# A change to a kernel

A Trainium2 kernel in raw Bass. Each change is traced through the code before it is run; then its result is given, and at the end why.

## The inputs

From the reference program:

~~~python
kernel_name = 'mk_vit_tower_d1_tok_img768_r4_67b490'
~~~

The reference program's inputs, by name, type and shape:

~~~text
x: float32 [64, 3, 128, 128]
L0_tok_conv_w: float32 [192, 3, 16, 16]
L0_tok_conv_b: float32 [192]
L0_tok_wq: float32 [192, 192]
L0_tok_bq: float32 [192]
L0_tok_wk: float32 [192, 192]
L0_tok_bk: float32 [192]
L0_tok_wv: float32 [192, 192]
L0_tok_bv: float32 [192]
L0_tok_wo: float32 [192, 192]
L0_tok_bo: float32 [192]
L0_attn_ln_gamma: float32 [192]
L0_attn_ln_beta: float32 [192]
L0_attn_uv_W: float32 [192, 896]
L0_attn_uv_b: float32 [896]
L0_attn_gamma_qk: float32 [2, 128]
L0_attn_beta_qk: float32 [2, 128]
L0_attn_w_rel: float32 [255]
L0_attn_o_W: float32 [384, 192]
L0_attn_o_b: float32 [192]
L0_ffn_Wr: float32 [8, 192]
L0_ffn_W1: float32 [8, 768, 192]
L0_ffn_b1: float32 [8, 768]
L0_ffn_W2: float32 [8, 192, 768]
L0_ffn_b2: float32 [8, 192]
L0_ffn_sW1: float32 [768, 192]
L0_ffn_sb1: float32 [768]
L0_ffn_sW2: float32 [192, 768]
L0_ffn_sb2: float32 [192]
~~~

## The kernel

This version passes the check below. Parts that the changes do not touch are left out, as marked.

~~~python
from contextlib import ExitStack
import concourse.bass as bass
from concourse import mybir
F32 = mybir.dt.float32
F32R = mybir.dt.float32r
I32 = mybir.dt.int32
U32 = mybir.dt.uint32
ALU = mybir.AluOpType
ACT = mybir.ActivationFunctionType
AX = mybir.AxisListType
P = 128
B, CH, IMG, PATCH = 64, 3, 128, 16
EMB, HEADS = 192, 12
L = (IMG // PATCH) ** 2
T = B * L
HD = EMB // HEADS
PAIRS = HEADS // 2
GT = 512
G = T // GT
# ... lines 20 to 25 stand in the diff
E_GAU, S_GAU = 384, 128
EC = E_GAU // P
NE, TOPK = 8, 2
HID = 4 * EMB
HK = HID // P
SLOT = 2 * P
SLOTS = (T * TOPK) // SLOT + NE - 1
ROW = EMB + 2
# ... lines 34 to 37 left out
HT, HS = GT // 2, SUB // 2
QUARTERS = 4
QT = NT // QUARTERS
def declare(nc):
    shapes = dict(
        patches=[G, P, KP, GT], w_conv=[P, KP, EMB], b_conv=[P, 2], w_qkv=[P, 3, 3 * EMB],
        head_mask=[P, 2], w_o=[HC + 1, 2, EMB], w_uv=[P, 3, WUV], ln_gamma=[P, 3], ln_beta=[P, 2, REST],
        qk_gain=[P, 2, 2], qk_shift=[P, 2, 2], rope=[P, 2, L], rel_bias=[P, P], w_gau=[P, EC, EMB],
        b_gau=[1, EMB], w_route=[P, 2, NE], w1=[NE, P, 3, HID], w2=[P, NE, HK, EMB], b2=[1, NE * EMB],
        ws1=[P, 3, HID], ws2=[P, HK, EMB], bs2=[1, EMB], consts=[P, 2 * P + NE + SLOTS + 1],
    )
    d = {k: nc.dram_tensor(k, s, F32, kind="ExternalInput").ap() for k, s in shapes.items()}
    d["pad_rows"] = nc.dram_tensor("pad_rows", [SLOT, ROW], F32, kind="ExternalInput").ap()
    d["token_ids"] = nc.dram_tensor("token_ids", [P, NT], F32, kind="ExternalInput").ap()
# ... lines 52 to 54 left out
    d["slot_rows"] = nc.dram_tensor("slot_rows", [(SLOTS + 1) * SLOT, ROW], F32, kind="Internal").ap()
    return d
def least(eng, sem, n):
    if not isinstance(n, int) or n > 0:
        eng.wait_ge(sem, n)
def apart(eng, passed):
    eng.sem_inc(passed, 1)
class Packed:
    def __init__(self, sb, name, cols):
        self.hi = sb(name + "_hi", [P, cols], F32R)
        self.lo = sb(name + "_lo", [P, cols], F32R)
        self.both = sb(name + "_both", [P, cols], F32R)
        self.rest = sb(name + "_rest", [REST, cols], F32R)
    def weights(self, cols):
        return [t[:, cols] for t in (self.hi, self.lo, self.hi, self.both, self.rest)]
    def activations(self, cols):
        return [t[:, cols] for t in (self.hi, self.hi, self.lo, self.both, self.rest)]
# ... lines 72 to 75 left out
def round_weights(act, w, raw, done):
    act.activation(w.hi[:], raw[0], ACT.Copy).then_inc(done, 1)
    act.activation(w.both[:], raw[1], ACT.Copy).then_inc(done, 1)
    act.activation(w.rest[:], raw[2][0:REST], ACT.Copy).then_inc(done, 1)
def rest_of_weights(dve, w, raw, rounded, done):
    dve.wait_ge(rounded, 1)
    dve.tensor_tensor(w.lo[:], raw[0], w.hi[:].bitcast(F32), ALU.subtract).then_inc(done, 1)
    dve.wait_ge(rounded, 3)
    dve.tensor_tensor(w.rest[0:TAIL], raw[2][0:TAIL], w.rest[0:TAIL].bitcast(F32), ALU.subtract).then_inc(done, 1)
    dve.tensor_tensor(w.rest[REST - 1:REST], raw[2][REST - 1:REST], w.rest[REST - 1:REST].bitcast(F32), ALU.subtract).then_inc(done, 1)
def build_program(nc, d):
    with ExitStack() as whole:
# ... lines 88 to 117 stand in the diff
    rel_bias = sb("rel_bias_sb", [P, P])
    w_gau = sb("w_gau_sb", [P, EC, EMB])
    b_gau = sb("b_gau_sb", [P, EMB])
    w_route = sb("w_route_sb", [P, 2, NE])
    rope_tab = sb("rope_tab", [P, 3, 2, L])
    minus_half = sb("minus_half", [P, SUB])
# ... lines 124 to 130 stand in the diff
    k_a = sb("k_a", [P, 4, GT])
    k_b = sb("k_b", [P, 2, GT])
    v_ones = sb("v_ones", [P, SUB, PAIRS, 2, 2 * VH])
    row_max = sb("row_max", [P, 2, 2, PAIRS])
    probs = sb("probs", [P, 2, PAIRS, 2, L])
# ... lines 136 to 138 left out
    att_t = sb("att_t", [HC + 1, 2, 2, P])
    h1 = sb("h1", [P, SUB, EMB])
    stats1 = sb("stats1", [P, SUB, 6])
# ... lines 142 to 147 stand in the diff
    u_t = sb("u_t", [P, EC, GT])
    base = sb("base", [P, 2, GT])
    rope_1 = sb("rope_1", [P, 2, GT])
    rope_2 = sb("rope_2", [P, 2, GT])
    qk_t = sb("qk_t", [P, 2, GT])
    v_nat = sb("v_nat", [P, SUB, E_GAU])
    biased = sb("biased", [P, SUB, P])
    gated = sb("gated", [P, EC, GT])
    h2 = sb("h2", [P, SUB, EMB])
    stats2 = sb("stats2", [P, SUB, 6])
# ... lines 158 to 167 stand in the diff
    xn_turned, uv_done, gqk_done, kv_done = sem("xn_turned"), sem("uv_done"), sem("gqk_done"), sem("kv_done")
    gau_done, x3_turned, route_done, fold_done = sem("gau_done"), sem("x3_turned"), sem("route_done"), sem("fold_done")
    const_ready, fold_ready = sem("const_ready"), sem("fold_ready")
    tok_hi, tok_lo, xn_hi, xn_lo = sem("tok_hi"), sem("tok_lo"), sem("xn_hi"), sem("xn_lo")
    qkv_hi, qkv_lo, uv_hi, uv_lo = sem("qkv_hi"), sem("qkv_lo"), sem("uv_hi"), sem("uv_lo")
# ... lines 173 to 184 left out
    logits_read, coef2_step = sem("logits_read"), sem("coef2_step")
    dve_passed, pe_passed = sem("dve_passed"), sem("pe_passed")
    h2_kept, x3_kept, x3_t_kept = sem("h2_kept"), sem("x3_kept"), sem("x3_t_kept")
# ... lines 188 to 195 stand in the diff
        (qk_gain, d["qk_gain"]), (qk_shift, d["qk_shift"]), (rope, d["rope"]), (rel_bias, d["rel_bias"]),
        (w_gau, d["w_gau"]), (w_route, d["w_route"]), (consts, d["consts"]),
    ]
    N_WEIGHTS = len(weights) + 1
    ALL_WEIGHTS = 16 * N_WEIGHTS
    N_FOLDS = 13
    N_CONST = 11
    def peeled(eng, first, both, last):
        first(0)
        with eng.Fori(1, G - 1) as g:
            both(g, True)
        both(G - 1, False)
        last(G - 1)
    def cut(j):
        return slice(P, EMB) if j else slice(0, P)
    def images(t):
        return t.rearrange("p (i n) -> p i n", n=L)
    def by_image(t):
        return t[:].rearrange("p q (i n) -> p q i n", n=L)
    def of_base(t):
        return t.rearrange("p (i n) -> p i n", n=L).unsqueeze(1).broadcast_to([P, 2, GT // L, L])
    def table(i):
        return rope_tab[:, i, :, :].unsqueeze(2).broadcast_to([P, 2, GT // L, L])
# ... lines 219 to 223 left out
        return t.rearrange("p (a h e) -> p a h e", h=2, e=HD)
    def score_banks(s):
        return 2 - 2 * (s % 2)
# ... lines 227 to 260 stand in the diff
        sp.wait_ge(x3_kept, 16 * G)
        sp.wait_ge(x3_t_kept, 32 * G)
    @block.gpsimd
    def _(pool):
# ... lines 265 to 267 left out
        for n, tile in enumerate(cleared + ones):
            pool.memset(tile, 0.0 if n < len(cleared) else 1.0).then_inc(const_ready, 1)
            pool.wait_ge(const_ready, n + 1)
        for n, (tile, value) in enumerate(((minus_half, -0.5), (eps, EPS), (one, 1.0), (minus_one, -1.0))):
            pool.memset(tile[:], value).then_inc(const_ready, 1)
            pool.wait_ge(const_ready, len(cleared + ones) + n + 1)
        for n, (rows, value) in enumerate(((slice(TAIL, REST), 0.0), (slice(TAIL, TAIL + 1), 1.0), (slice(REST - 1, REST), 1.0))):
            pool.memset(biased[rows], value).then_inc(rows_set, 1)
            pool.wait_ge(rows_set, n + 1)
        def coef1(g):
            pool.wait_ge(var1_ready, g + 1)
            if not isinstance(g, int) or g > 0:
# ... lines 280 to 295 left out
            pool.tensor_tensor(coef[:, 6, :], coef[:, 1, :], one[:], ALU.add).then_inc(coef1_ready, 1)
            pool.tensor_tensor(coef[:, 7, :], coef[:, 1, :], coef[:, 3, :], ALU.mult).then_inc(coef1_ready, 1)
# ... lines 298 to 301 left out
        def rope_second(g):
            pool.wait_ge(fold_ready, N_FOLDS)
            pool.wait_ge(silu_ready, 9 * g + 2)
            least(pool, rope_ready, g)
            pool.tensor_tensor(by_image(rope_2), of_base(base[:, 1, :]), table(1), ALU.mult).then_inc(rope_2_half, 1)
            pool.wait_ge(rope_2_half, g + 1)
            pool.tensor_tensor(by_image(rope_2), by_image(rope_2), table(2), ALU.add).then_inc(rope_2_ready, 1)
        def coef2_of(g):
# ... lines 310 to 313 left out
            pool.tensor_tensor(coef2[:, 2, :], coef2[:, 1, :], mean_var2[:, :, 0], ALU.mult).then_inc(coef2_step, 1)
            pool.wait_ge(coef2_step, 2 * g + 2)
            pool.tensor_tensor(coef2[:, 2, :], coef2[:, 2, :], minus_one[:], ALU.mult).then_inc(coef2_ready, 1)
        def both(g, more):
            add_b_gau(g - 1)
            coef1(g)
            coef2_of(g - 1)
            rope_second(g)
# ... lines 322 to 325 left out
            add_b_gau(g)
            coef2_of(g)
        pool.wait_ge(weights_in, ALL_WEIGHTS)
# ... lines 329 to 336 stand in the diff
                act.activation(part, psum[0:n, j, :], ACT.Identity, bias=b_conv[0:n, j:j + 1]).then_inc(tok_hi, 1)
        def q_a_out(g):
            least(act, scores_done, SUB * g)
            act.wait_ge(qk_done, 3 * g + 1)
            for h in range(2):
                act.activation(q_a[:, :, h, :], images(psum[:, 2, :]), ACT.Copy, scale=head_mask[:, h:h + 1]).then_inc(qk_by_act, 1)
        def k_out(g):
            act.wait_ge(qk_done, 3 * g + 2)
            for a in range(2):
                act.activation(k_b[32 * a:32 * a + 32, a, :], psum[64 + 32 * a:96 + 32 * a, 3, :], ACT.Copy).then_inc(qk_by_act, 1)
            act.wait_ge(qk_done, 3 * g + 3)
            for a in range(2):
                act.activation(k_a[32 * a:32 * a + 32, a, :], psum[32 * a:32 * a + 32, 4, :], ACT.Copy).then_inc(qk_by_act, 1)
        def v_out(g, half):
            least(act, pv_done, SUB * g)
            act.wait_ge(v_done, 2 * g + half + 1)
            for i in range(2):
                act.activation(v_dest(half, i), v_src(half, i), ACT.Copy).then_inc(v_ready, 1)
        def exp(g, s):
            act.wait_ge(shifted, SUB * g + s + 1)
            x = probs[:, s % 2, :, :, :]
            act.activation(x, x, ACT.Exp).then_inc(exp_done, 1)
        def probs_t_out(g, s):
            act.wait_ge(probs_turned, SUB * g + s + 1)
            least(act, pv_done, SUB * g + s - 1)
            act.activation(probs_t[:, s % 2, 0:3, :], psum[:, score_banks(s), 0:384], ACT.Copy).then_inc(probs_t_act, 1)
# ... lines 363 to 368 left out
        def h1_out(g, s):
            act.wait_ge(proj_done, SUB * g + s + 1)
            least(act, xn_ready, SUB * g)
            least(act, h1_plus_act, SUB * g)
            act.activation(h1[:, s, :], psum[:, 5, 2 * P:2 * P + EMB], ACT.Copy).then_inc(h1_ready, 1)
        def residual(g):
            act.wait_ge(coef1_ready, 2 * g + 2)
            least(act, h2_ready, 2 * g)
            for s in range(SUB):
                act.activation(h1_plus[:, s, :], h1[:, s, :], ACT.Identity, scale=coef[:, 6, s:s + 1],
                               bias=coef[:, 5, s:s + 1]).then_inc(h1_plus_act, 1)
        def xn_t_out(g, j):
            act.wait_ge(xn_turned, 2 * g + j + 1)
            least(act, uv_done, 9 * g)
            for part in ([xn_t.hi[:]] if j == 0 else [xn_t.both[0:TAIL], xn_t.rest[0:TAIL]]):
                act.activation(part, psum[0:part.shape[0], 6 + j, :], ACT.Copy).then_inc(xn_hi, 1)
# ... lines 385 to 390 left out
        def x3_t_out(g, j):
            act.wait_ge(x3_turned, 2 * g + j + 1)
            least(act, route_done, 2 * g)
            least(act, x3_t_kept, 32 * g)
            n = TAIL if j else P
            act.activation(x3_t[0:n, j, :], psum[0:n, 5, :], ACT.Copy).then_inc(x3_t_ready, 1)
        def x3_out(g):
            act.wait_ge(coef2_ready, g + 1)
            least(act, x3_kept, 16 * g)
            least(act, x3_turned, 2 * g)
            for s in range(SUB):
# ... lines 402 to 407 stand in the diff
            exp(g, 3)
            att_t_out(g, 1)
# ... lines 410 to 422 stand in the diff
            xn_t_out(g, 1)
            k_out(g + 1)
            v_out(g + 1, 0)
# ... lines 426 to 435 left out
        def both(g, more):
            b = g - 1
            residual(b)
            exp(g, 2)
# ... lines 440 to 460 stand in the diff
            if more:
                q_a_out(g + 1)
                k_out(g + 1)
                v_out(g + 1, 0)
                v_out(g + 1, 1)
            tanh_of(g, 0)
            x3_out(b)
            if more:
                exp(g + 1, 0)
            tanh_of(g, 1)
            x3_t_out(b, 0)
            if more:
                exp(g + 1, 1)
            tanh_of(g, 2)
            x3_t_out(b, 1)
            if more:
                probs_t_out(g + 1, 0)
            tanh_of(g, 3)
            if more:
                probs_t_out(g + 1, 1)
            tanh_of(g, 4)
        def back(g):
            residual(g)
            for k in range(5, 9):
                tanh_of(g, k)
            x3_out(g)
# ... lines 487 to 500 stand in the diff
        v_out(0, 1)
        exp(0, 0)
        exp(0, 1)
        probs_t_out(0, 0)
        probs_t_out(0, 1)
        peeled(act, front, both, back)
    @block.tensor
# ... lines 508 to 522 stand in the diff
        def qk(g, m):
            pe.wait_ge(tok_hi, 3 * g + 3)
# ... lines 525 to 530 left out
            product(pe, psum[:, 2 + m, :], w_qkv.weights(slice(P * m, P * m + P)), tok.activations(slice(0, GT))).then_inc(qk_done, 1)
        def v(g, half):
            for s in range(2):
                t = P * (2 * half + s)
                m = product(pe, psum[:, half, EMB * s:EMB * s + EMB], tok.activations(slice(t, t + P)),
                            w_qkv.weights(slice(2 * EMB, 3 * EMB)))
# ... lines 537 to 629 left out
        def turn_x3(g, j, h1_count):
# ... lines 631 to 637 left out
            for s in range(SUB):
                t = slice(P * s, P * s + P)
                m = pe.transpose(psum[0:(TAIL if j else P), 5, t], x3[:, s, cut(j)], ident)
            m.then_inc(x3_turned, 1)
        def route(g, subtiles):
            pe.wait_ge(x3_t_ready, 2 * g + 2)
            for s in subtiles:
                for j in range(2):
                    k = TAIL if j else P
                    m = mm(psum[:, 5, NE * s:NE * s + NE], x3_t[0:k, j, P * s:P * s + P], w_route[0:k, j, :], j == 0, j == 1)
            m.then_inc(route_done, 1)
        def front(g):
# ... lines 650 to 653 left out
            turn_probs(g, 2)
            proj(g, 1)
# ... lines 656 to 669 stand in the diff
            turn_xn(g, 1)
            qk(g + 1, 2)
            v(g + 1, 0)
            v(g + 1, 1)
            pe.wait_ge(uv_hi, 3)
            pe.wait_ge(uv_lo, 3)
# ... lines 676 to 687 left out
        def both(g, more):
# ... lines 689 to 699 left out
            pv(g, 2)
            turn_probs(g, 3)
# ... lines 702 to 721 stand in the diff
                qk(g + 1, 1)
            turn_xn(g, 0)
# ... lines 724 to 754 left out
        def back(g):
# ... lines 756 to 762 left out
            gau(g, 1, (0, 0))
            turn_x3(g, 0, SUB * g + SUB)
# ... lines 765 to 780 stand in the diff
        for m in range(3):
            qk(0, m)
        v(0, 0)
# ... lines 784 to 789 stand in the diff
        scores(0, 2)
        pv(0, 1)
        peeled(pe, front, both, back)
    @block.vector
    def _(dve):
# ... lines 795 to 814 stand in the diff
            hi, lo = (tok.both[0:TAIL], tok.both[TAIL:P]) if j else (tok.hi[:], tok.lo[:])
            n = hi.shape[0]
            dve.scalar_tensor_tensor(lo, psum[0:n, j, :], b_conv[0:n, j:j + 1], hi.bitcast(F32), ALU.add, ALU.subtract).then_inc(tok_lo, 1)
        def xn_lo_out(g, j):
            dve.wait_ge(xn_hi, 3 * g + (3 if j else 1))
            least(dve, uv_done, 9 * g)
            hi, lo = (xn_t.both[0:TAIL], xn_t.both[TAIL:P]) if j else (xn_t.hi[:], xn_t.lo[:])
            dve.tensor_tensor(lo, psum[0:hi.shape[0], 6 + j, :], hi.bitcast(F32), ALU.subtract).then_inc(xn_lo, 1)
        def qk_out(g):
            least(dve, scores_done, SUB * g)
            dve.wait_ge(qk_done, 3 * g + 2)
            for h in range(2):
                dve.tensor_scalar(q_b[0:64, :, h, :], images(psum[0:64, 3, :]), head_mask[0:64, h:h + 1], None, ALU.mult).then_inc(qk_by_dve, 1)
# ... lines 828 to 830 left out
        def shift(g, s):
            dve.wait_ge(scores_done, SUB * g + s + 1)
            x = psum[:, score_banks(s):score_banks(s) + 2, 0:PAIRS * L].rearrange("p i (a k) -> p i a k", k=L)
# ... lines 834 to 837 left out
            dve.tensor_tensor(probs[:, s % 2].rearrange("p a i k -> p i a k"), x, top.unsqueeze(3).broadcast_to([P, 2, PAIRS, L]), ALU.subtract)\
# ... lines 839 to 861 left out
        def moments1_end(g, stat_base):
# ... lines 863 to 867 left out
            dve.tensor_scalar(coef[:, 0, :], mean_var1[:, :, 1], EPS, None, ALU.add).then_inc(var1_ready, 1)
        def xn_out(g):
            dve.wait_ge(coef1_ready, 2 * g + 2)
            least(dve, xn_turned, 2 * g)
            for s in range(SUB):
                dve.tensor_scalar(xn[:, s, :], h1[:, s, :], mean_var1[:, s, 0:1], coef[:, 7, s:s + 1],
                                  ALU.subtract, ALU.mult).then_inc(xn_ready, 1)
        def silu(g, k):
# ... lines 876 to 882 left out
            dve.scalar_tensor_tensor(dest, tanh[:, k % 3, 0:cols], 1.0, psum[:, bank, 0:cols], ALU.add, ALU.mult)\
               .then_inc(silu_ready, 1)
        def rope_first(g):
            dve.wait_ge(silu_ready, 9 * g + 1)
            dve.tensor_tensor(by_image(rope_1), of_base(base[:, 0, :]), table(0), ALU.mult).then_inc(rope_1_ready, 1)
        def rope_out(g):
# ... lines 889 to 891 left out
            dve.tensor_tensor(qk_t[:], rope_1[:], rope_2[:], ALU.add).then_inc(rope_ready, 1)
        def kern_out(g):
            dve.wait_ge(gqk_done, g + 1)
            least(dve, kv_done, EC * g)
            dve.scalar_tensor_tensor(biased[:], psum[:, 7, :].rearrange("p (s n) -> p s n", n=P), 1.0 / L,
                                     rel_bias[:].unsqueeze(1).broadcast_to([P, SUB, P]), ALU.mult, ALU.add).then_inc(biased_ready, 1)
            dve.wait_ge(biased_ready, g + 1)
            dve.scalar_tensor_tensor(biased[:], biased[:], 0.0, biased[:], ALU.max, ALU.mult).then_inc(kern_ready, 1)
# ... lines 900 to 905 stand in the diff
            dve.wait_ge(gau_done, 2 * g + half + 1)
            dve.wait_ge(h1_plus_ready, g + 1)
            least(dve, h2_kept, 16 * g)
            s = slice(2 * half, 2 * half + 2)
            dve.tensor_tensor(h2[:, s, :], psum[:, 7 - half, 0:2 * EMB].rearrange("p (s e) -> p s e", e=EMB),
                              h1_plus[:, s, :], ALU.add).then_inc(h2_ready, 1)
        def moments2(g, stat_base):
# ... lines 913 to 921 left out
            dve.tensor_scalar(coef2[:, 0, :], mean_var2[:, :, 1], EPS, None, ALU.add).then_inc(var2_ready, 1)
        def logits_out(g):
            dve.wait_ge(route_done, 2 * g + 2)
            dve.tensor_copy(logits_all[:, bass.ds(SUB * g, SUB), :], psum[:, 5, 0:SUB * NE].rearrange("p (s e) -> p s e", e=NE)).then_inc(logits_read, 1)
        def front(g):
# ... lines 927 to 942 stand in the diff
            silu(g, 0)
            shift(g + 1, 0)
# ... lines 945 to 954 left out
        def both(g, more):
# ... lines 956 to 958 left out
            silu(b, 5)
            shift(g, 3)
# ... lines 961 to 972 stand in the diff
                moments1(g, s)
            moments1_end(g, 16 * g - 8)
            if more:
                tok_lo_out(g + 1, 0)
            if more:
                tok_lo_out(g + 1, 1)
# ... lines 979 to 1004 left out
        def back(g):
# ... lines 1006 to 1011 left out
                gate_out(g, c)
            h2_out(g, 0)
# ... lines 1014 to 1025 stand in the diff
        probs_t_out(0, 0)
        probs_t_out(0, 1)
        normalise(0, 0)
        shift(0, 2)
        peeled(dve, front, both, back)
        dve.wait_ge(logits_read, G)
def experts(nc, d, scope, psum, w2, x3_all, ws1_raw, logits_all, consts, ident):
    def sb(name, shape, dt=F32):
        return scope.enter_context(nc.sbuf_tensor(name, shape, dt))
    def sem(name):
        return scope.enter_context(nc.semaphore(name))
    tri = consts[:, P:2 * P]
    experts_iota = consts[:, 2 * P:2 * P + NE]
    slot_starts = consts[:, 2 * P + NE:2 * P + NE + SLOTS + 1]
    w1 = Packed(sb, "w1", NE * HID)
    b2 = sb("b2_sb", [P, NE, EMB])
    ws1 = Packed(sb, "ws1", HID)
    ws2_hi = sb("ws2_hi", [P, HK, EMB], F32R)
    ws2_lo = sb("ws2_lo", [P, HK, EMB], F32R)
    h_t = sb("h_t", [P, 2, HK, SLOT])
    h_t_flat = h_t[:].rearrange("p q c t -> p (q c t)")
    ws2_raw = h_t_flat[:, 0:HK * EMB].rearrange("p (c n) -> p c n", n=EMB)
# ... lines 1048 to 1052 left out
    x3_t = Packed(sb, "x3_t", HT)
# ... lines 1054 to 1077 left out
    x3t_in, shared_in, b2_in, w2_in, h2_loaded = sem("x3t_in"), sem("shared_in"), sem("b2_in"), sem("w2_in"), sem("h2_loaded")
    shared_hi, shared_lo, rows_copied, bias_scaled = sem("shared_hi"), sem("shared_lo"), sem("rows_copied"), sem("bias_scaled")
    x_hi, x_lo, hs_done, hs_hi_ready, hs_lo_ready = sem("x_hi"), sem("x_lo"), sem("hs_done"), sem("hs_hi_ready"), sem("hs_lo_ready")
# ... lines 1081 to 1121 left out
    def _(sp):
        def load_x3(g, half):
            t = slice(HT * half, HT * half + HT)
            for j, n in ((0, P), (1, TAIL)):
                sp.dma_start(x3_in[0:n, j, :], d["x3t"][bass.ds(g, 1), 0:n, j, t].rearrange("a p t -> p (a t)")).then_inc(x3t_in, 16)
        def load_h2(g, half):
            sp.dma_start(h2_in, d["h2"][bass.ds(g, 1), :, HS * half:HS * half + HS, :].rearrange("a p s e -> p (a s) e")).then_inc(h2_loaded, 16)
        def load_w1_main(e):
            sp.dma_start(w1_raw[0], d["w1"][bass.ds(e, 1), :, 0, :].rearrange("a p n -> p (a n)")).then_inc(w1_main_in, 16)
        def load_w1_tail(e):
            for i in (1, 2):
                sp.dma_start(w1_raw[i], d["w1"][bass.ds(e, 1), :, i, :].rearrange("a p n -> p (a n)")).then_inc(w1_tail_in, 16)
        def load(s, par):
            sp.dma_start(x_slot[:, par], d["slot_rows"][bass.ds(SLOT * s, SLOT), :].rearrange("(j p) w -> p j w", p=P)).then_inc(x_slot_in[par], 16)
        load_x3(0, 0)
        sp.dma_start(ws2_raw, d["ws2"]).then_inc(shared_in, 16)
        sp.dma_start(bs2[:], d["bs2"].broadcast_to([P, EMB])).then_inc(shared_in, 16)
        load_h2(0, 0)
        sp.dma_start(b2[:].rearrange("p e n -> p (e n)"), d["b2"].broadcast_to([P, NE * EMB])).then_inc(b2_in, 16)
        def store(h):
            sp.wait_ge(shared_ready, HS * h + HS)
            sp.dma_start(d["out"][bass.ds(HT * h, HT), :].rearrange("(s p) e -> p s e", p=P), out_rows).then_inc(out_stored, 16)
        def half_group(g, half, first, more):
            h = 2 * g + half
            if more:
                sp.wait_ge(x_hi, 3 * h + 3)
                sp.wait_ge(x_lo, 2 * h + 2)
# ... lines 1149 to 1184 left out
    def _(pool):
# ... lines 1186 to 1189 left out
        def load_w2(experts):
            for e in experts:
                pool.dma_start(w2[:, e], d["w2"][:, e]).then_inc(w2_in, 16)
        def dispatch(k, q):
            for t in range(QT * q, QT * q + QT):
                pool.indirect_dma_start(out=d["slot_rows"], out_offset=bass.IndirectOffsetOnAxis(ap=rows[:, k, t:t + 1], axis=0),
                                        in_=x3_all[:, t, :], in_offset=None).then_inc(dispatched[q], 16)
# ... lines 1197 to 1203 left out
        pool.tensor_copy(x3_all[:, :, EMB], gate[:, 0, :]).then_inc(gate_set, 1)
        pool.wait_ge(gate_set, 1)
        for q in range(QUARTERS + 2):
            if q < QUARTERS:
                dispatch(0, q)
            if 0 <= q - 1 < QUARTERS:
                pool.wait_ge(dispatched[q - 1], 16 * QT)
                pool.tensor_copy(x3_all[:, QT * (q - 1):QT * q, EMB], gate[:, 1, QT * (q - 1):QT * q]).then_inc(gate_set, 1)
# ... lines 1212 to 1217 left out
        def take_meta(s, par, half):
            pool.wait_ge(x_slot_in[par], 16 * (half + 1))
            apart(pool, pool_passed)
            pool.tensor_copy(meta[:, bass.ds(s, 1)].rearrange("p a j w -> p (a j) w"), x_slot[:, par, :, EMB:ROW]).then_inc(meta_ready, 1)
        def add_rows(s, par, half):
# ... lines 1223 to 1225 left out
            for j in range(2):
                apart(pool, pool_passed)
                pool.tensor_copy(tokens[:, j:j + 1], meta[:, bass.ds(s, 1), j, 1]).then_inc(tokens_ready, 1)
# ... lines 1229 to 1231 left out
                pool.indirect_dma_start(out=d["out"], out_offset=bass.IndirectOffsetOnAxis(ap=tokens[:, j:j + 1], axis=0),
                                        in_=y_slot[:, j, 1, :], in_offset=None, compute_op=ALU.add).then_inc(added, 16)
# ... lines 1234 to 1236 left out
        pool.wait_ge(added, 32 * SLOTS)
    @block.scalar
    def _(act):
        def x_hi_out(h):
            act.wait_ge(x3t_in, 32 * (h + 1))
            least(act, hs_done, HK * h)
            act.activation(x3_t.hi[:], x3_in[:, 0, :], ACT.Copy).then_inc(x_hi, 1)
            for part in (x3_t.both[0:TAIL], x3_t.rest[0:TAIL]):
                act.activation(part, x3_in[0:TAIL, 1, :], ACT.Copy).then_inc(x_hi, 1)
        def hs_hi_out(h, half):
            least(act, ys_done, HS * h)
            for c in range(HK):
                act.wait_ge(hs_done, HK * h + c + 1)
                act.activation(hs_hi[:, c, :], psum[:, hs_bank(half, c), 0:HT], ACT.Relu).then_inc(hs_hi_ready, 1)
        def w1_main_hi(e):
            act.wait_ge(w1_main_in, 16 * (e + 1))
            act.activation(expert_part(w1.hi, e), w1_raw[0], ACT.Copy).then_inc(w1_hi, 1)
        def w1_tail_hi(e):
            act.wait_ge(w1_tail_in, 32 * (e + 1))
            act.activation(expert_part(w1.rest, e), w1_raw[2][0:REST], ACT.Copy).then_inc(w1_hi, 1)
            act.activation(expert_part(w1.both, e), w1_raw[1], ACT.Copy).then_inc(w1_hi, 1)
# ... lines 1258 to 1272 left out
        act.activation(x3_t.rest[TAIL:REST], x3_in[TAIL:REST, 1, :], ACT.Copy).then_inc(rows_copied, 1)
        x_hi_out(0)
        act.wait_ge(shared_in, SHARED_LOADS)
        act.activation(ws2_hi[:], ws2_raw, ACT.Copy).then_inc(shared_hi, 1)
        groups(act, group)
        w1_tail_hi(NE - 1)
        def x_t_out(s):
            act.wait_ge(x_turned, s + 1)
            least(act, h_done, HK // 2 * s)
            act.activation(x3_t.hi[:], psum[:, 0, 0:SLOT], ACT.Copy).then_inc(x_t_hi, 1)
            for part in (x3_t.both[0:TAIL], x3_t.rest[0:TAIL]):
                act.activation(part, psum[0:TAIL, 0, SLOT:2 * SLOT], ACT.Copy).then_inc(x_t_hi, 1)
        def h_out(s, par, b):
            least(act, y_done, 2 * s - 2)
            act.wait_ge(h_done, HK // 2 * s + b + 1)
            act.activation(h_t[:, par, 2 * b:2 * b + 2, :].rearrange("p c t -> p (c t)"), h_pair(b), ACT.Relu).then_inc(h_by_act, 1)
        def y_out(s):
            act.wait_ge(meta_ready, s + 1)
            least(act, added, 32 * s)
            for j in range(2):
                act.wait_ge(y_plain_ready, 2 * s + j + 1)
                act.activation(y_slot[:, j, 1, :], y_slot[:, j, 0, :], ACT.Copy, scale=meta[:, bass.ds(s, 1), j, 0]).then_inc(y_ready, 1)
        def w1_out(s):
            e = act.value_load(slot_expert[0:1, bass.ds(s, 1)], min_val=0, max_val=NE - 1)
            least(act, h_done, HK // 2 * s)
            for now, w in ((ws1.hi, w1.hi), (ws1.both, w1.both)):
                act.activation(now[:], w[:, bass.ds(HID * e, HID)], ACT.Copy).then_inc(w1_by_act, 1)
# ... lines 1300 to 1307 left out
        act.wait_ge(hs_done, HK * HALVES)
# ... lines 1309 to 1318 left out
    def _(pe):
        def hs(h, half):
            pe.wait_ge(x_hi, 3 * h + 3)
            pe.wait_ge(x_lo, 2 * h + 2)
            for c in range(HK):
                least(pe, hs_lo_ready, HK * h + c - 3)
                product(pe, psum[:, hs_bank(half, c), 0:HT], ws1.weights(slice(P * c, P * c + P)), x3_t.activations(slice(0, HT))).then_inc(hs_done, 1)
# ... lines 1326 to 1559 left out
def lay_out(x):
# ... lines 1561 to 1578 left out
    patches = a["x"].reshape(G, B // G, CH, side, PATCH, side, PATCH).transpose(0, 2, 4, 6, 1, 3, 5)
    patches = patches.reshape(G, KP, P, GT).transpose(0, 2, 1, 3)
    w_conv = a["L0_tok_conv_w"].reshape(EMB, KP, P).transpose(2, 1, 0)
    wq, wk, wv, wo = (a[f"L0_tok_w{c}"].T for c in "qkvo")
    bq, bk, bv, bo = (a[f"L0_tok_b{c}"] for c in "qkvo")
    w_qkv = packed(np.concatenate([wq, wk[:, P:], wk[:, :P], wv], 1), np.concatenate([bq, bk[P:], bk[:P], bv]))
# ... lines 1585 to 1588 left out
    w_uv = packed(np.concatenate([uv, uv[:, base_cols]], 1), np.concatenate([uvb, uvb[base_cols]]))
# ... lines 1590 to 1604 left out
    rope = np.stack([np.concatenate([cos, cos]), np.concatenate([-sin, sin])], 1)
# ... lines 1606 to 1612 left out
    consts = np.concatenate([
        np.eye(P), np.triu(np.ones((P, P)), 1), np.tile(np.arange(NE), (P, 1)), np.tile(SLOT * np.arange(SLOTS + 1), (P, 1)),
    ], 1)
    pad_rows = np.zeros((SLOT, ROW), np.float32)
    pad_rows[:, EMB + 1] = T + np.arange(SLOT)
    token_ids = (np.arange(NT)[None, :] * P + np.arange(P)[:, None]).astype(np.float32)
    w1 = np.stack([packed(a["L0_ffn_W1"][e].T, a["L0_ffn_b1"][e]) for e in range(NE)])
    w2 = a["L0_ffn_W2"].transpose(0, 2, 1).reshape(NE, HK, P, EMB).transpose(2, 0, 1, 3)
    w = dict(
        patches=patches, w_conv=w_conv, b_conv=columns(a["L0_tok_conv_b"]), w_qkv=w_qkv, head_mask=head_mask,
        w_o=w_o, w_uv=w_uv, ln_gamma=ln_gamma, ln_beta=ln_beta,
        qk_gain=pair_up(gq), qk_shift=pair_up(bqk), rope=rope, rel_bias=rel_bias,
        w_gau=a["L0_attn_o_W"].reshape(EC, P, EMB).transpose(1, 0, 2), b_gau=a["L0_attn_o_b"][None],
        w_route=w_route, w1=w1, w2=w2, b2=a["L0_ffn_b2"].reshape(1, -1),
        ws1=packed(a["L0_ffn_sW1"].T, a["L0_ffn_sb1"]), ws2=a["L0_ffn_sW2"].T.reshape(HK, P, EMB).transpose(1, 0, 2),
# ... lines 1628 to 1637 left out
~~~

## The check

Each version is built for the chip and then run in the instruction-level simulator with its race detector on. The run must end, and the outputs must be finite and agree with the reference within bounds. A version can fail by a data race, a semaphore race, a deadlock, NaN or inf, wrong values, a read of memory that it has not written, or a refusal by the build. The simulator fills memory that was never written with NaN and refuses most reads of bytes that still belong to an earlier tile.

## Change 1, to the kernel above

~~~diff
--- before.py
+++ after.py
@@ -20,6 +20,7 @@
 SUB = GT // P
 NT = T // P
 KP = CH * PATCH * PATCH // P
+RING = 3
 HC = EMB // 2
 TAIL = EMB - P
 REST = 97
@@ -88,30 +89,31 @@
         def keep(name, shape, dt=F32):
             return whole.enter_context(nc.sbuf_tensor(name, shape, dt))
         psum = whole.enter_context(nc.psum_tensor("psum", [P, 8, 512], F32))
-        w2 = keep("w2_sb", [P, NE, HK, EMB])
-        w2_flat = w2[:].rearrange("p e c n -> p (e c n)")
+        w2_flat = keep("w2_sb", [P, max(NE * HK * EMB, NT * ROW + KP * GT)])
+        w2 = w2_flat[:, 0:NE * HK * EMB].rearrange("p (e c n) -> p e c n", c=HK, n=EMB)
         x3_all = w2_flat[:, 0:NT * ROW].rearrange("p (t w) -> p t w", w=ROW)
+        patches = w2_flat[:, NT * ROW:NT * ROW + KP * GT].rearrange("p (c t) -> p c t", t=GT)
         ws1_raw = [w2_flat[:, NT * ROW + HID * i:NT * ROW + HID * i + HID] for i in range(3)]
         logits_all = keep("logits_all", [P, NT, NE])
         consts = keep("consts_sb", [P, 2 * P + NE + SLOTS + 1])
         ident = consts[:, 0:P]
         with ExitStack() as scope:
-            front_and_back(nc, d, scope, psum, x3_all, ws1_raw, logits_all, consts, ident)
+            front_and_back(nc, d, scope, psum, x3_all, patches, ws1_raw, logits_all, consts, ident)
         with ExitStack() as scope:
             experts(nc, d, scope, psum, w2, x3_all, ws1_raw, logits_all, consts, ident)
-def front_and_back(nc, d, scope, psum, x3_all, ws1_raw, logits_all, consts, ident):
+def front_and_back(nc, d, scope, psum, x3_all, patches, ws1_raw, logits_all, consts, ident):
     def sb(name, shape, dt=F32):
         return scope.enter_context(nc.sbuf_tensor(name, shape, dt))
     def sem(name):
         return scope.enter_context(nc.semaphore(name))
-    w_conv = sb("w_conv_sb", [P, KP, EMB])
+    w_conv_hi = sb("w_conv_hi", [P, KP, EMB], F32R)
+    w_conv_lo = sb("w_conv_lo", [P, KP, EMB], F32R)
     b_conv = sb("b_conv_sb", [P, 2])
     w_qkv = Packed(sb, "w_qkv", 3 * EMB)
     head_mask = sb("head_mask_sb", [P, 2])
     w_o = sb("w_o_sb", [HC + 1, 2, EMB])
     w_uv = Packed(sb, "w_uv", WUV)
     gamma = sb("gamma_sb", [P, 3])
-    beta = sb("beta_sb", [P, 2, REST])
     qk_gain = sb("qk_gain_sb", [P, 2, 2])
     qk_shift = sb("qk_shift_sb", [P, 2, 2])
     rope = sb("rope_sb", [P, 2, L])
@@ -124,7 +126,8 @@
     eps = sb("eps", [P, SUB])
     one = sb("one", [P, SUB])
     minus_one = sb("minus_one", [P, SUB])
-    patches = sb("patches_sb", [P, KP, GT])
+    patch_hi = sb("patch_hi", [P, RING, GT], F32R)
+    patch_lo = sb("patch_lo", [P, RING, GT], F32R)
     tok = Packed(sb, "tok", GT)
     q_a = sb("q_a", [P, GT // L, 2, L])
     q_b = sb("q_b", [P, GT // L, 2, L])
@@ -142,6 +145,7 @@
     mean_var1 = sb("mean_var1", [P, SUB, 2])
     coef = sb("coef", [P, 8, SUB])
     h1_plus = sb("h1_plus", [P, SUB, EMB])
+    beta = h1_plus[:].rearrange("p s e -> p (s e)")[:, 0:2 * REST].rearrange("p (j r) -> p j r", r=REST)
     xn = sb("xn", [P, SUB, EMB])
     xn_t = Packed(sb, "xn_t", GT)
     tanh = sb("tanh", [P, 3, 512])
@@ -158,10 +162,14 @@
     mean_var2 = sb("mean_var2", [P, SUB, 2])
     coef2 = sb("coef2", [P, 3, SUB])
     x3 = sb("x3", [P, SUB, EMB])
-    x3_t = sb("x3_t", [P, 2, GT])
-    weights_in, patch_weights_in = sem("weights_in"), sem("patch_weights_in")
+    x3_t = gated[:, 0:2]
+    weights_in, patch_weights_in, qkv_in = sem("weights_in"), sem("patch_weights_in"), sem("qkv_in")
     patches_in = sem("patches_in")
+    first_patches_in = [sem(f"first_patches_in{i}") for i in range(KP // 2)]
     pads_in, shared_in = sem("pads_in"), sem("shared_in")
+    w_conv_rounded, w_conv_split = sem("w_conv_rounded"), sem("w_conv_split")
+    patches_rounded, patches_split = sem("patches_rounded"), sem("patches_split")
+    chunk_done = sem("chunk_done")
     conv_done, qk_done, v_done = sem("conv_done"), sem("qk_done"), sem("v_done")
     scores_done, probs_turned, pv_done = sem("scores_done"), sem("probs_turned"), sem("pv_done")
     att_turned, proj_done = sem("att_turned"), sem("proj_done")
@@ -188,8 +196,10 @@
     qkv_raw = [v_nat[:].rearrange("p s e -> p (s e)")[:, 3 * EMB * i:3 * EMB * i + 3 * EMB] for i in range(2)]
     qkv_raw.append(u_t[:].rearrange("p c t -> p (c t)")[:, 0:3 * EMB])
     uv_raw = [t[:].rearrange("p q t -> p (q t)") for t in (base, rope_1, rope_2)]
-    patch_weights = [(w_conv, d["w_conv"]), (b_conv, d["b_conv"])]
-    weights = [(t, d["w_qkv"][:, i]) for i, t in enumerate(qkv_raw)] + [(t, d["w_uv"][:, i]) for i, t in enumerate(uv_raw)]
+    w_conv_raw = probs[:].rearrange("p s a h k -> p (s a h k)")[:, 0:KP * EMB].rearrange("p (c n) -> p c n", n=EMB)
+    patch_weights = [(w_conv_raw, d["w_conv"]), (b_conv, d["b_conv"])]
+    qkv_weights = [(t, d["w_qkv"][:, i]) for i, t in enumerate(qkv_raw)]
+    weights = [(t, d["w_uv"][:, i]) for i, t in enumerate(uv_raw)]
     weights += [
         (head_mask, d["head_mask"]),
         (w_o, d["w_o"]), (gamma, d["ln_gamma"]), (beta, d["ln_beta"]),
@@ -227,34 +237,43 @@
     block = scope.enter_context(nc.Block())
     @block.sync
     def _(sp):
-        sp.dma_start(patches[:], d["patches"][0]).then_inc(patches_in, 16)
         for tile, src in patch_weights:
             sp.dma_start(tile[:], src).then_inc(patch_weights_in, 16)
+        for i, loaded in enumerate(first_patches_in):
+            sp.dma_start(patches[:, 2 * i:2 * i + 2, :], d["patches"][0, :, 2 * i:2 * i + 2, :]).then_inc(loaded, 16)
+        for tile, src in qkv_weights:
+            sp.dma_start(tile, src).then_inc(qkv_in, 16)
         for tile, src in weights:
             sp.dma_start(tile[:], src).then_inc(weights_in, 16)
         sp.dma_start(b_gau[:], d["b_gau"].broadcast_to([P, EMB])).then_inc(weights_in, 16)
-        sp.dma_start(d["slot_rows"].rearrange("(s p) w -> s p w", p=SLOT),
-                     d["pad_rows"].unsqueeze(0).broadcast_to([SLOTS + 1, SLOT, ROW])).then_inc(pads_in, 16)
-        sp.dma_start(x3_all[:, :, EMB + 1:EMB + 2], d["token_ids"].unsqueeze(2),
-                     allow_slow_non_contiguous=True).then_inc(pads_in, 16)
-        for i, t in enumerate(ws1_raw):
-            sp.dma_start(t, d["ws1"][:, i]).then_inc(shared_in, 16)
         def load_patches(g):
-            sp.wait_ge(conv_done, 2 * g)
-            sp.dma_start(patches[:], d["patches"][bass.ds(g, 1)].rearrange("a p c t -> p (a c) t")).then_inc(patches_in, 16)
-        def store(g):
+            sp.wait_ge(patches_split, KP * g)
+            sp.dma_start(patches, d["patches"][bass.ds(g, 1)].rearrange("a p c t -> p (a c) t")).then_inc(patches_in, 16)
+        def store_h2(g):
             sp.wait_ge(h2_ready, 2 * g + 2)
             sp.dma_start(d["h2"][bass.ds(g, 1)].rearrange("a p s e -> p (a s) e"), h2[:]).then_inc(h2_kept, 16)
+        def store_x3(g):
             sp.wait_ge(x3_ready, SUB * g + SUB)
             sp.dma_start(x3_all[:, bass.ds(SUB * g, SUB), 0:EMB], x3[:]).then_inc(x3_kept, 16)
             sp.wait_ge(x3_t_ready, 2 * g + 2)
             for j, n in ((0, P), (1, TAIL)):
                 sp.dma_start(d["x3t"][bass.ds(g, 1), 0:n, j, :].rearrange("a p t -> p (a t)"), x3_t[0:n, j, :]).then_inc(x3_t_kept, 16)
-        def both(g, more):
-            if more:
-                load_patches(g + 1)
-            store(g - 1)
-        peeled(sp, lambda g: load_patches(1), both, store)
+        load_patches(1)
+        sp.dma_start(d["slot_rows"].rearrange("(s p) w -> s p w", p=SLOT),
+                     d["pad_rows"].unsqueeze(0).broadcast_to([SLOTS + 1, SLOT, ROW])).then_inc(pads_in, 16)
+        sp.dma_start(x3_all[:, :, EMB + 1:EMB + 2], d["token_ids"].unsqueeze(2),
+                     allow_slow_non_contiguous=True).then_inc(pads_in, 16)
+        load_patches(2)
+        with sp.Fori(0, G - 3) as g:
+            store_h2(g)
+            load_patches(g + 3)
+            store_x3(g)
+        sp.wait_ge(patches_split, KP * G)
+        for i, t in enumerate(ws1_raw):
+            sp.dma_start(t, d["ws1"][:, i]).then_inc(shared_in, 16)
+        with sp.Fori(G - 3, G) as g:
+            store_h2(g)
+            store_x3(g)
         sp.wait_ge(pads_in, 32)
         sp.wait_ge(shared_in, 48)
         sp.wait_ge(h2_kept, 16 * G)
@@ -329,8 +348,18 @@
         peeled(pool, front, both, back)
     @block.scalar
     def _(act):
+        def round_patches(g, chunks=(0, KP)):
+            least(act, patches_in, 16 * g)
+            for c in range(*chunks):
+                if isinstance(g, int) and g == 0:
+                    act.wait_ge(first_patches_in[c // 2], 16)
+                least(act, chunk_done, KP * g + c - RING + 1)
+                act.activation(patch_hi[:, c % RING, :], patches[:, c, :], ACT.Copy).then_inc(patches_rounded, 1)
         def conv_out(g, j):
-            act.wait_ge(conv_done, 2 * g + j + 1)
+            if j == 0:
+                act.wait_ge(conv_done, g + 1)
+            else:
+                act.wait_ge(chunk_done, KP * g + KP)
             least(act, v_done, 2 * g)
             for part in ([tok.hi[:]] if j == 0 else [tok.both[0:TAIL], tok.rest[0:TAIL]]):
                 n = part.shape[0]
@@ -402,6 +431,7 @@
                 act.activation(x3[:, s, :], h2[:, s, :], ACT.Identity, scale=coef2[:, 1, s:s + 1],
                                bias=coef2[:, 2, s:s + 1]).then_inc(x3_ready, 1)
         def front(g):
+            round_patches(g + 1, (0, 3))
             exp(g, 2)
             att_t_out(g, 0)
             h1_out(g, 0)
@@ -410,13 +440,14 @@
             probs_t_out(g, 2)
             h1_out(g, 1)
             probs_t_out(g, 3)
-            act.wait_ge(fold_ready, 3)
-            round_weights(act, w_uv, uv_raw, uv_hi)
             att_t_out(g, 2)
             h1_out(g, 2)
-            conv_out(g + 1, 0)
+            round_patches(g + 1, (3, 6))
+            act.wait_ge(fold_ready, N_FOLDS)
+            round_weights(act, w_uv, uv_raw, uv_hi)
             att_t_out(g, 3)
             h1_out(g, 3)
+            conv_out(g + 1, 0)
             conv_out(g + 1, 1)
             q_a_out(g + 1)
             xn_t_out(g, 0)
@@ -440,21 +471,28 @@
             att_t_out(g, 0)
             tanh_of(b, 5)
             h1_out(g, 0)
+            if more:
+                round_patches(g + 1, (0, 2))
             att_t_out(g, 1)
             exp(g, 3)
             tanh_of(b, 6)
             h1_out(g, 1)
             probs_t_out(g, 2)
             tanh_of(b, 7)
+            if more:
+                round_patches(g + 1, (2, 3))
             probs_t_out(g, 3)
             tanh_of(b, 8)
             att_t_out(g, 2)
+            if more:
+                round_patches(g + 1, (3, 4))
             h1_out(g, 2)
+            if more:
+                round_patches(g + 1, (4, 6))
             att_t_out(g, 3)
+            h1_out(g, 3)
             if more:
                 conv_out(g + 1, 0)
-            h1_out(g, 3)
-            if more:
                 conv_out(g + 1, 1)
             xn_t_out(g, 0)
             xn_t_out(g, 1)
@@ -487,14 +525,17 @@
             x3_t_out(g, 0)
             x3_t_out(g, 1)
         act.wait_ge(patch_weights_in, 32)
-        act.wait_ge(weights_in, ALL_WEIGHTS)
+        act.activation(w_conv_hi[:], w_conv_raw, ACT.Copy).then_inc(w_conv_rounded, 1)
+        round_patches(0)
         act.wait_ge(const_ready, N_CONST)
+        act.wait_ge(qkv_in, 48)
         round_weights(act, w_qkv, qkv_raw, qkv_hi)
         act.wait_ge(rows_set, 3)
         for t in (tok, xn_t):
             act.activation(t.rest[TAIL:REST], biased[TAIL:REST].rearrange("p s n -> p (s n)"), ACT.Copy).then_inc(rows_copied, 1)
         conv_out(0, 0)
         conv_out(0, 1)
+        act.wait_ge(weights_in, ALL_WEIGHTS)
         q_a_out(0)
         k_out(0)
         v_out(0, 0)
@@ -508,15 +549,20 @@
     def _(pe):
         def mm(out, lhs, rhs, start, stop):
             return pe.matmul(out, lhs, rhs, start=start, stop=stop)
-        def conv(g, j, chunks=(0, KP)):
+        def conv(g, chunks=(0, KP)):
             if chunks[0] == 0:
-                pe.wait_ge(patches_in, 16 * (g + 1))
                 least(pe, probs_t_act, SUB * g)
                 least(pe, probs_t_dve, SUB * g)
             for c in range(*chunks):
-                m = mm(psum[0:(TAIL if j else P), j, :], w_conv[:, c, cut(j)], patches[:, c, :], c == 0, c == KP - 1)
-            if chunks[1] == KP:
-                m.then_inc(conv_done, 1)
+                pe.wait_ge(patches_split, KP * g + c + 1)
+                for j in range(2):
+                    w_hi, w_lo = w_conv_hi[:, c, cut(j)], w_conv_lo[:, c, cut(j)]
+                    x_hi, x_lo = patch_hi[:, c % RING, :], patch_lo[:, c % RING, :]
+                    for i, (w, x) in enumerate(((w_hi, x_hi), (w_lo, x_hi), (w_hi, x_lo))):
+                        m = mm(psum[0:(TAIL if j else P), j, :], w, x, c == 0 and i == 0, c == KP - 1 and i == 2)
+                    if j == 0 and c == KP - 1:
+                        m.then_inc(conv_done, 1)
+                m.then_inc(chunk_done, 1)
         def two(out, lhs, rhs):
             mm(out, lhs(HC + 1, 0), rhs(HC + 1, 0), True, False)
             return mm(out, lhs(HC, 1), rhs(HC, 1), False, True)
@@ -656,14 +702,14 @@
             pv(g, 2)
             turn_probs(g, 3)
             turn_att(g, 2)
-            conv(g + 1, 0, (0, 3))
+            conv(g + 1, (0, 2))
             pv(g, 3)
             proj(g, 2)
-            conv(g + 1, 0, (3, 6))
+            conv(g + 1, (2, 3))
             turn_att(g, 3)
-            conv(g + 1, 1, (0, 2))
+            conv(g + 1, (3, 5))
             proj(g, 3)
-            conv(g + 1, 1, (2, 6))
+            conv(g + 1, (5, 6))
             qk(g + 1, 0)
             qk(g + 1, 1)
             turn_xn(g, 0)
@@ -702,20 +748,20 @@
             uv(b, 8)
             turn_att(g, 2)
             if more:
-                conv(g + 1, 0, (0, 2))
+                conv(g + 1, (0, 1))
             kv(b, 0)
             pv(g, 3)
             proj(g, 2)
             if more:
-                conv(g + 1, 0, (2, 4))
+                conv(g + 1, (1, 3))
             kv(b, 1)
             turn_att(g, 3)
             kv(b, 2)
             if more:
-                conv(g + 1, 0, (4, 6))
+                conv(g + 1, (3, 4))
             proj(g, 3)
             if more:
-                conv(g + 1, 1)
+                conv(g + 1, (4, 6))
             gau(b, 0, (0, 0))
             if more:
                 qk(g + 1, 0)
@@ -765,16 +811,8 @@
             turn_x3(g, 1, 0)
             route(g, (0, 1))
             route(g, (2, 3))
-        pe.wait_ge(patch_weights_in, 32)
-        conv(0, 0)
-        conv(0, 1)
-        pe.wait_ge(weights_in, ALL_WEIGHTS)
-        pe.wait_ge(const_ready, N_CONST)
-        for n in range(2):
-            for j in range(2):
-                k = TAIL if j else P
-                m = mm(psum[0:REST, 6 + n, :], beta[0:k, j, :], uv_raw[j][0:k, 512 * n:512 * n + 512], j == 0, j == 1)
-        m.then_inc(fold_done, 1)
+        pe.wait_ge(w_conv_split, 1)
+        conv(0)
         pe.wait_ge(qkv_hi, 3)
         pe.wait_ge(qkv_lo, 3)
         pe.wait_ge(rows_copied, 2)
@@ -784,6 +822,13 @@
         v(0, 1)
         scores(0, 0)
         scores(0, 1)
+        pe.wait_ge(weights_in, ALL_WEIGHTS)
+        pe.wait_ge(const_ready, N_CONST)
+        for n in range(2):
+            for j in range(2):
+                k = TAIL if j else P
+                m = mm(psum[0:REST, 6 + n, :], beta[0:k, j, :], uv_raw[j][0:k, 512 * n:512 * n + 512], j == 0, j == 1)
+        m.then_inc(fold_done, 1)
         turn_probs(0, 0)
         turn_probs(0, 1)
         pv(0, 0)
@@ -795,20 +840,24 @@
         def fold(ins, n):
             ins.then_inc(fold_ready, 1)
             dve.wait_ge(fold_ready, n)
-        def prepare():
+        def rotary_tables():
             dve.wait_ge(rows_copied, 2)
+            for q in range(2):
+                fold(dve.tensor_scalar(rope_tab[:, 0, q, :], rope[:, 0, :], qk_gain[:, q, 0:1], 0.5, ALU.mult, ALU.mult), 5 * q + 1)
+                fold(dve.tensor_scalar(rope_tab[:, 1, q, :], rope[:, 1, :], qk_gain[:, q, 1:2], 0.5, ALU.mult, ALU.mult), 5 * q + 2)
+                fold(dve.tensor_scalar(rope_tab[:, 2, q, :], rope[:, 0, :], qk_shift[:, q, 0:1], None, ALU.mult), 5 * q + 3)
+                fold(dve.tensor_scalar(biased[:, q, 0:L], rope[:, 1, :], qk_shift[:, q, 1:2], None, ALU.mult), 5 * q + 4)
+                fold(dve.tensor_tensor(rope_tab[:, 2, q, :], rope_tab[:, 2, q, :], biased[:, q, 0:L], ALU.add), 5 * q + 5)
+        def fold_norm():
             dve.wait_ge(fold_done, 1)
-            fold(dve.tensor_scalar(uv_raw[0], uv_raw[0], gamma[:, 0:1], None, ALU.mult), 1)
-            fold(dve.tensor_scalar(uv_raw[1], uv_raw[1], gamma[:, 1:2], None, ALU.mult), 2)
+            fold(dve.tensor_scalar(uv_raw[0], uv_raw[0], gamma[:, 0:1], None, ALU.mult), 11)
+            fold(dve.tensor_scalar(uv_raw[1], uv_raw[1], gamma[:, 1:2], None, ALU.mult), 12)
             raw = uv_raw[2][0:REST].rearrange("p (a b) -> p a b", a=2)
-            fold(dve.scalar_tensor_tensor(raw, raw, gamma[0:REST, 2:3], psum[0:REST, 6:8, :], ALU.mult, ALU.add), 3)
-            for q in range(2):
-                fold(dve.tensor_scalar(rope_tab[:, 0, q, :], rope[:, 0, :], qk_gain[:, q, 0:1], 0.5, ALU.mult, ALU.mult), 5 * q + 4)
-                fold(dve.tensor_scalar(rope_tab[:, 1, q, :], rope[:, 1, :], qk_gain[:, q, 1:2], 0.5, ALU.mult, ALU.mult), 5 * q + 5)
-                fold(dve.tensor_scalar(rope_tab[:, 2, q, :], rope[:, 0, :], qk_shift[:, q, 0:1], None, ALU.mult), 5 * q + 6)
-                fold(dve.tensor_scalar(biased[:, q, 0:L], rope[:, 1, :], qk_shift[:, q, 1:2], None, ALU.mult), 5 * q + 7)
-                fold(dve.tensor_tensor(rope_tab[:, 2, q, :], rope_tab[:, 2, q, :], biased[:, q, 0:L], ALU.add), 5 * q + 8)
-            rest_of_weights(dve, w_uv, uv_raw, uv_hi, uv_lo)
+            fold(dve.scalar_tensor_tensor(raw, raw, gamma[0:REST, 2:3], psum[0:REST, 6:8, :], ALU.mult, ALU.add), N_FOLDS)
+        def split_patches(g, chunks=(0, KP)):
+            for c in range(*chunks):
+                dve.wait_ge(patches_rounded, KP * g + c + 1)
+                dve.tensor_tensor(patch_lo[:, c % RING, :], patches[:, c, :], patch_hi[:, c % RING, :].bitcast(F32), ALU.subtract).then_inc(patches_split, 1)
         def tok_lo_out(g, j):
             dve.wait_ge(tok_hi, 3 * g + (3 if j else 1))
             least(dve, v_done, 2 * g)
@@ -900,6 +949,9 @@
         def gate_out(g, c):
             dve.wait_ge(kv_done, EC * g + c + 1)
             least(dve, gau_done, 2 * g)
+            if c == 0:
+                least(dve, route_done, 2 * g)
+                least(dve, x3_t_kept, 32 * g)
             dve.scalar_tensor_tensor(gated[:, c, :], u_t[:, c, :], 0.25, psum[:, 6 + c % 2, :], ALU.mult, ALU.mult)\
                .then_inc(gated_ready, 1)
         def h2_out(g, half):
@@ -927,16 +979,19 @@
             normalise(g, 1)
             shift(g, 3)
             probs_t_out(g, 2)
+            split_patches(g + 1, (0, 3))
             normalise(g, 2)
             probs_t_out(g, 3)
-            prepare()
+            fold_norm()
             normalise(g, 3)
+            split_patches(g + 1, (3, 6))
+            rest_of_weights(dve, w_uv, uv_raw, uv_hi, uv_lo)
             for s in range(SUB):
                 moments1(g, s)
             moments1_end(g, 0)
             tok_lo_out(g + 1, 0)
+            tok_lo_out(g + 1, 1)
             xn_out(g)
-            tok_lo_out(g + 1, 1)
             xn_lo_out(g, 0)
             xn_lo_out(g, 1)
             qk_out(g + 1)
@@ -961,12 +1016,18 @@
             kern_out(b)
             silu(b, 6)
             probs_t_out(g, 2)
+            if more:
+                split_patches(g + 1, (0, 2))
             silu(b, 7)
             normalise(g, 2)
             probs_t_out(g, 3)
             silu(b, 8)
+            if more:
+                split_patches(g + 1, (2, 4))
             gate_out(b, 0)
             normalise(g, 3)
+            if more:
+                split_patches(g + 1, (4, 6))
             gate_out(b, 1)
             gate_out(b, 2)
             for s in range(SUB):
@@ -1014,12 +1075,15 @@
             h2_out(g, 1)
             moments2(g, 16 * g + 8)
             logits_out(g)
-        dve.wait_ge(patch_weights_in, 32)
-        dve.wait_ge(weights_in, ALL_WEIGHTS)
+        dve.wait_ge(w_conv_rounded, 1)
+        dve.tensor_tensor(w_conv_lo[:], w_conv_raw, w_conv_hi[:].bitcast(F32), ALU.subtract).then_inc(w_conv_split, 1)
+        split_patches(0)
         dve.wait_ge(const_ready, N_CONST)
         rest_of_weights(dve, w_qkv, qkv_raw, qkv_hi, qkv_lo)
         tok_lo_out(0, 0)
         tok_lo_out(0, 1)
+        dve.wait_ge(weights_in, ALL_WEIGHTS)
+        rotary_tables()
         qk_out(0)
         shift(0, 0)
         shift(0, 1)
~~~

### Trace

**Step 1, the diff in order.**
- `RING = 3` is new. `w2_flat` becomes the tensor, with `w2` a view of it. `patches` moves to columns 6208 to 9280 of it.
- `w_conv_hi/lo` and `patch_hi/lo` are F32R tensors. `beta` is a view of `h1_plus`, `w_conv_raw` a view of `probs`, and `x3_t` a view of `gated[:, 0:2]`.
- New semaphores: `qkv_in`, three `first_patches_in`, `w_conv_rounded/split`, `patches_rounded/split`, `chunk_done`.
- Sync: the load order changes, `store` splits into `store_h2` and `store_x3`, and there are two Fori loops.
- Scalar: `round_patches`, new `conv_out` waits, later `uv` rounding.
- Tensor: `conv` is by chunk, both halves interleaved over banks 0 and 1. The beta fold moves behind `scores(0, 1)`.
- Vector: `prepare` splits into `rotary_tables` and `fold_norm`. `split_patches` is new, `gate_out` gains two waits, and the prologue changes.

**Step 2, space and shapes.** KP = 6, NT = 32, ROW = 194, G = 8. The two maxima are 9216 and 6208 + 3072 = 9280 columns, so the tensor grows by 256 bytes. In the front scope 4608 + 776 + 12288 + 4096 = 21768 bytes go, and 9216 + 12288 + 256 = 21760 come. The sum falls by 8 bytes. The expert scope grows by 256 bytes; its total cannot be formed from the printed lines. `w_conv_raw` needs 1152 of the 1536 columns of `probs`; beta needs 194 of 768.

**Step 3, who fills and frees `w_conv_raw`.** The DMA increments `patch_weights_in`. Scalar waits 32, rounds, and increments `w_conv_rounded`. Vector waits for that and subtracts. `probs` is first written by `shift(0, 0)`, after its wait for `scores_done`, which Tensor increments only behind its own wait for `w_conv_split`, and Scalar's read lies behind `w_conv_rounded`. Vector lost its own wait for `b_conv`, but the same increment follows Scalar's wait for 32, which covers both loads.

**Step 4, the ring.** With chunk n = 6g + c, the slot is c % 3, equal to n % 3 since 6 is a multiple of 3. Scalar waits for `chunk_done` at `KP * g + c - RING + 1` = n - 2, so chunk n - 3 is finished. For n = 3 that is 1; for g = 1, c = 5 it is 9. Vector writes `patch_lo` after `patches_rounded` n + 1, which follows the same wait. Tensor waits for `patches_split` n + 1. The increment sits on the last matmul of j = 1, and matmuls complete in program order. The ring holds.

**Step 5, the patches buffer.** Group 0 comes under three semaphores, each waited for in full. `load_patches(g)` waits for `patches_split` 6g, and each split follows Scalar's read of the same chunk. `round_patches(g)` waits for `patches_in` 16g; load 1 gives 16. Loads 1 and 2 stand outside the loop, and g = 0..4 issues 3 to 7. Then the wait for 48 precedes the `ws1_raw` loads into the overlapping columns. No reader of patches is left at that point.

**Step 6, PSUM banks.** Is bank 1 taken too early? Chunk 0 waits for `probs_t_act` and `probs_t_dve` of all four subtiles, so the odd subtile's banks 0 and 1 are evacuated. The visible neighbours use bank 5 (`proj`), 6 and 7 (`kv`, `gau`). The destinations of `pv`, `turn_att` and `uv` are left out; banks 0 to 3 serve scores while `tanh_of` runs, which points away from them. The start flag is set once per bank, at c = 0, i = 0, and the clear covers that bank only. `conv_out(g, 0)` reads bank 0 after the last j = 0 matmul, and `conv_out(g, 1)` waits for `KP * g + KP`.

**Step 7, beta in `h1_plus`.** First overwrite: `residual(0)`, after `coef1_ready` 2. That needs `var1_ready`, from `moments1_end`, behind `fold_norm`, which waits for `fold_done`. The fold matmuls precede it. The chain is complete.

**Step 8, `x3_t` in `gated`.** `x3_t_out(b, 0)` waits for `x3_turned`; x3 needs `coef2_ready`, which needs both halves of h2, so both `gau_done` increments of b have occurred. In return `gate_out(b, 0)` waits for `route_done` 2b and `x3_t_kept` 32b, exactly two route increments and two DMAs per earlier group. Chunks 1 and 2 follow on the same queue. For b = 7: 14 and 224, the latter from `store_x3(6)`.

**Step 9, can those waits deadlock?** `store_x3(b - 1)` stands behind `load_patches(b + 2)`, which needs groups up to b + 1 split. Group b + 1 is split in Vector's `both(b)`, and `gate_out(b, 0)` runs in `both(b + 1)`. `route(b - 1)` is in left-out lines, but it writes bank 5, which `proj(g, 0)` needs, before the visible `kv(b, 0)`. No cycle appears.

**Step 10, front(0).** Scalar's round of chunk 5 needs `chunk_done` 9, from `conv(1, (2, 3))` after `proj(0, 2)`. That projection is fed by `att_t_out(0, 2)`, ahead of the rounding. Only then does Scalar wait for `fold_ready` 13. Vector reaches `fold_norm` after `probs_t_out(0, 3)`, needing nothing later from Scalar. `conv(3, 5)` needs split 11, placed before `rest_of_weights`. `proj(0, 3)` waits for `att_t_out(0, 3)`, behind the weight rounding, which is free to run.

**Step 11, a middle trip.** Vector's `split_patches(g + 1, (2, 4))` needs chunk 3 rounded, hence chunk 0 convolved. `conv(g + 1, (0, 1))` follows `turn_att(g, 2)`, whose `normalise(g, 2)` is already issued. `split(4, 6)` stands before `gate_out(b, 1)`; chunk 5 needs chunk 2 convolved, in `conv(1, 3)`, after `kv(b, 0)`, `pv(g, 3)` and `proj(g, 2)` only. `kv(b, 2)` reuses bank 6, read by `gate_out(b, 0)`, which is earlier. `load_patches(g + 1)` waits for h2 of group g - 2, made one trip earlier. It all moves.

**Step 12, prologue and counts.** Fold values run 1 to 10 in `rotary_tables`, then 11, 12, 13. `biased` is used as scratch after `rows_copied` 2. `consts` is in `weights`, and Tensor waits for `ALL_WEIGHTS` before its first transpose. Scalar waits for it before `q_a_out` reads `head_mask`, Vector before `rotary_tables`. `w_qkv` rounding waits for `qkv_in` 48, three loads. `uv_raw` is overwritten by `silu` (`base`), `rope_first` (`rope_1`) and `rope_second` (`rope_2`) only after `rest_of_weights` on Vector and Tensor's `uv_hi` and `uv_lo` waits.

**Step 13, values.** Three products hi·hi, lo·hi, hi·lo drop only the lo·lo term. Vector and Scalar write the F32R operands as they do in `Packed`, and the subtraction reads the high part through a bitcast. PSUM is not an operand of the new patch operations.

**Step 14, weighing.** No printed fault was found. The remaining doubt lies in unseen bank choices and the expert scope's 256 bytes. The riskiest access is `gated` shared with `x3_t`, closed by `least(dve, x3_t_kept, 32 * g)` and the route wait beside it. The forecast is a pass.

Verdict before the run: it passes the check (chance of passing: 84 in 100).

### Result

The version passed the check.

## Why change 1 passed

A near version deadlocked:

~~~text
DeadlockException: Deadlock detected!
simulate(): machine quiescent with 35 timeline(s) still parked — deadlock:
  core 0 I-1127: parked on SemWait { wait: SyncWait { sync_type: semaphore, id: 152, ant_name: Some("att_t_ready"), wait_mode: sem_ge_imm, wait_value: Some(4), wait_reg: None }, receive_overhead_ns: 29 }
  core 0 I-212: parked on SemWait { wait: SyncWait { sync_type: semaphore, id: 155, ant_name: Some("var1_ready"), wait_mode: sem_ge_imm, wait_value: Some(1), wait_reg: None }, receive_overhead_ns: 35 }
[cut]
~~~

From that version to this one:

~~~diff
--- before.py
+++ after.py
@@ -446,7 +446,7 @@
             act.wait_ge(fold_ready, N_FOLDS)
             round_weights(act, w_uv, uv_raw, uv_hi)
-            conv_out(g + 1, 0)
             att_t_out(g, 3)
             h1_out(g, 3)
+            conv_out(g + 1, 0)
             conv_out(g + 1, 1)
             q_a_out(g + 1)
@@ -491,8 +491,7 @@
                 round_patches(g + 1, (4, 6))
             att_t_out(g, 3)
+            h1_out(g, 3)
             if more:
                 conv_out(g + 1, 0)
-            h1_out(g, 3)
-            if more:
                 conv_out(g + 1, 1)
             xn_t_out(g, 0)
@@ -984,7 +983,7 @@
             normalise(g, 2)
             probs_t_out(g, 3)
-            split_patches(g + 1, (3, 6))
             fold_norm()
             normalise(g, 3)
+            split_patches(g + 1, (3, 6))
             rest_of_weights(dve, w_uv, uv_raw, uv_hi, uv_lo)
             for s in range(SUB):
~~~

The most fragile place is Scalar's `front(0)`. Tensor issues `conv(g + 1, (3, 5))`, `proj(g, 3)`, then `conv(g + 1, (5, 6))`. The last chunk makes `conv_done` 2, for which `conv_out(1, 0)` waits. `proj(0, 3)` needs Scalar's `att_t_out(0, 3)`. Here `att_t_out(g, 3)` and `h1_out(g, 3)` stand before `conv_out(g + 1, 0)`, so the projection is released before Scalar waits for the convolution.

The near version put `conv_out(g + 1, 0)` before `att_t_out(g, 3)`. Scalar then waits for `conv_done` 2, Tensor is held at `proj(0, 3)`, and the fourth attention copy is never issued. The message's wait for `att_t_ready` 4 fits that projection (likely; it names no engine). The wait for `var1_ready` 1 fits Pool's `coef1(0)`: likely a consequence, since Vector's moments need the missing h1.

The rule comes from the code: a wait in an engine's stream must not need work that another engine issues only after something later in that same stream.

In the base kernel `conv_out(g + 1, 0)` also preceded `att_t_out(g, 3)`. It was safe because all of half 0 was convolved by `conv(g + 1, 0, (3, 6))`, before `proj(g, 3)`. Interleaving the halves by chunk moved that finish behind it.

On a chip. No chip run of this version is shown, and a pass in the simulator leaves that open.

The trace in hindsight. The forecast was right. Step 10 comes closest to deciding it: it notes that `proj(0, 3)` waits for `att_t_out(0, 3)`, "behind the weight rounding, which is free to run", and that is correct. It never adds that `conv_out(1, 0)` needs `conv_done` 2 from a chunk issued after `proj(0, 3)`, so the real risk is only half closed. Step 11 omits the same ordering for the middle trips.

Step 11 is false in "after `kv(b, 0)`, `pv(g, 3)` and `proj(g, 2)` only": `uv(b, 8)`, `turn_att(g, 2)` and `conv(g + 1, (0, 1))` also precede `conv(1, 3)`. The conclusion stands.

Step 6 rests on a guess about unseen banks, and step 9 on the left-out place of `route`. The result settles both in the simulator, and the expert scope's 256 bytes as well.

To carry over. When a matmul series is re-cut so that its first output finishes later in Tensor's order, list the Tensor work now ahead of that finish, and check that each consumer waiting for it stands after every copy that this work needs from the same engine.
